# A change to a kernel

A Trainium2 kernel in raw Bass. Each change is traced through the code before it is run; then its result is given, and at the end why.

## The kernel

This version passes the check below. Parts that the changes do not touch are left out, as marked.

~~~python
import math
from contextlib import ExitStack
import concourse.bass as bass
from concourse import mybir
F32 = mybir.dt.float32
F32R = mybir.dt.float32r
BF16 = mybir.dt.bfloat16
I32 = mybir.dt.int32
ALU = mybir.AluOpType
ACT = mybir.ActivationFunctionType
AX = mybir.AxisListType
P = 128
# ... lines 13 to 15 left out
N = B * T
KB = D // P
TB = T // P
HALF = 512
HT = HALF // P
EPS = 1e-5
RSQRT_SEED = float(0x5F3759DF)
def memory(nc, ctx, stage):
    def sb(name, shape, dt=F32):
        return ctx.enter_context(nc.sbuf_tensor(f"{stage}_{name}", shape, dt))
    def ps(name, shape, dt=F32):
        return ctx.enter_context(nc.psum_tensor(f"{stage}_{name}", shape, dt))
# ... lines 28 to 32 left out
    def sem(name):
        semaphores.append(nc.alloc_semaphore(f"{stage}_{name}"))
        return semaphores[-1]
    return sb, ps, sem
def past(engine, sem, value):
    if not (isinstance(value, int) and value <= 0):
        engine.wait_ge(sem, value)
def half_of(rows, n):
    return rows.rearrange("(n t p) d -> n p t d", p=P, t=HT)[bass.ds(n, 1)].rearrange("a p t d -> p (a t) d")
def tile_of(rows, i):
    return rows.rearrange("(n p) d -> n p d", p=P)[bass.ds(i, 1)].rearrange("a p d -> p (a d)")
# ... lines 44 to 67 left out
def project_qkv(nc, x, Wqkv, bqkv, ffn_w1, ffn_w2, qk_parts, v_rows, w1T_parts, w2T_parts, w_mean):
# ... lines 69 to 72 left out
    ACC, RING = 4, 4
# ... lines 74 to 79 left out
    with ExitStack() as ctx:
        sb, ps, sem = memory(nc, ctx, "qkv")
# ... lines 82 to 96 left out
        ident = sb("ident", [P, P])
# ... lines 98 to 109 left out
        turned = ps("turned", [P, 2, HALF])
        acc = ps("acc", [P, ACC, HALF])
# ... lines 112 to 133 left out
        turned_ready = sem("turned_ready")
# ... lines 135 to 150 left out
        with nc.Block() as block:
# ... lines 152 to 234 left out
            def _(pe):
                pe.wait_ge(ident_step, 2)
                def turn(n, h):
                    pe.wait_ge(norm_ready, (n + 1) * HT)
                    for c in range(KB):
                        pe.wait_ge(xlo_ready, n * KB + c + 1)
                        for t in range(HT):
                            last = pe.transpose(turned[:, c % 2, t * P:(t + 1) * P],
                                                normed[:, h, t, c * P:(c + 1) * P], ident[:, :])
                        last.then_inc(turned_ready, 1)
# ... lines 245 to 248 left out
                def turn_group(n, m):
                    i = 2 * group_of(n) + m
                    pe.wait_ge(wq_rounded, i + 1)
                    for j in range(2):
                        past(pe, wq_copied, 2 * (i - 1) + j + 1)
                        bank = wq_turned[:, j].bitcast(BF16)
# ... lines 255 to 259 left out
                def products(n, h, weights):
                    for f in range(PER_HALF):
# ... lines 262 to 266 left out
                        bank = acc[:, f % ACC]
# ... lines 268 to 295 left out
            def _(act):
# ... lines 297 to 314 left out
                def pair(b, last, weights):
                    for h in range(2):
# ... lines 317 to 320 left out
                        for f in range(QF):
                            if late and f == LATE:
                                round_x(1, 1)
                            act.wait_ge(acc_read, ACC + n * PER_HALF + f + 1)
# ... lines 325 to 349 left out
            def _(dve):
                dve.sem_inc(acc_read, ACC)
# ... lines 352 to 372 left out
                def empty(n, f):
# ... lines 374 to 379 left out
                    else:
                        past(dve, v_stored[f - QF], n * 16)
                        dve.tensor_tensor(v_out[:, f - QF], acc[:, f % ACC], bias_v[:, :], ALU.add).then_inc(acc_read, 1)
                def mean_weights():
                    dve.wait_ge(wq_total, 1)
                    for m in range(2):
                        dve.tensor_reduce(w_sum[:, m:m + 1], wq_turned[:, 0, 4 * m:4 * m + 4], AX.X, ALU.add).then_inc(wq_step, 1)
# ... lines 387 to 398 left out
                def pair(b, last, weights):
                    for h in range(2):
# ... lines 401 to 404 left out
                        for f in range(PER_HALF):
# ... lines 406 to 410 left out
                            if f == (LATE if late else 1) and not last:
                                dve.wait_ge(turned_ready, (n + 1) * KB)
# ... lines 413 to 431 left out
def attend(nc, qk_parts, v_rows, o_parts):
    GH = P // DH
    QG = 2 * P
    JT = QG // P
    G = T // QG
    NG = HEADS // GH
    SLOPE = 2.0 ** -(2.0 ** -(math.log2(HEADS) - 3))
    PER_GROUP = GH * JT
    UNITS = G * PER_GROUP
    TURNS = B * HEADS // GH
    STACK = 3 * DH
    SPAN = 2 * T - P
    HB = TB // 2
    BIG = 3.0e38
    with ExitStack() as ctx:
        sb, ps, sem = memory(nc, ctx, "attend")
# ... lines 448 to 450 left out
        ident = sb("ident", [P, P])
# ... lines 452 to 466 left out
        turned = ps("turned", [P, 2, HB, P])
        out_acc = ps("out_acc", [P, 2 * QG])
# ... lines 469 to 481 left out
        turned_ready = [sem(f"turned_ready{x}") for x in range(2)]
# ... lines 483 to 488 left out
        out_ready = sem("out_ready")
# ... lines 490 to 509 left out
        with nc.Block() as block:
            @block.sync
            def _(sp):
                def body(turn):
                    first = isinstance(turn, int) and turn == 0
                    for h in range(GH):
                        if not first:
                            sp.wait_ge(scores_ready, turn * UNITS - PER_GROUP + JT * (h + 1))
# ... lines 518 to 530 left out
            def _(pool):
# ... lines 532 to 540 left out
                def tables(turn):
# ... lines 542 to 547 left out
                    for h in range(GH):
                        if not first:
                            pool.wait_ge(max_ready, turn * UNITS - PER_GROUP + JT * (h + 1))
# ... lines 551 to 568 left out
            def _(pe):
# ... lines 570 to 582 left out
                def turn_probs(turn, i):
                    u = turn * UNITS + i
                    pe.wait_ge(probs_ready, u + 1)
                    for x in range(2):
# ... lines 587 to 591 left out
                        last.then_inc(turned_ready[x], 1)
                def times_v(turn, qg, c):
                    group = turn * G + qg - 1
                    if c == 0:
                        for x in range(2):
                            pe.wait_ge(copied[x], (group + 1) * PER_GROUP)
                        if not (isinstance(group, int) and group == 0):
                            pe.wait_ge(out_ready, group)
# ... lines 600 to 634 left out
            def _(act):
                def exp(turn, i):
# ... lines 637 to 639 left out
                    if not (isinstance(u, int) and u < 2):
                        act.wait_ge(turned_ready[1], u - 1)
# ... lines 642 to 645 left out
                def copy(turn, i, x):
                    qg, h, j = split(i)
                    act.wait_ge(turned_ready[x], turn * UNITS + i + 1)
                    if i % PER_GROUP == 0 and exists(turn, qg, 2):
                        act.wait_ge(pv_step, (turn * G + qg - 1) * TB)
                    act.copy(probsT[:, qg % 2, x * HB:(x + 1) * HB, h, j * P:(j + 1) * P], turned[:, x]).then_inc(copied[x], 1)
                def round_out(turn, qg):
                    group = turn * G + qg - 2
                    act.wait_ge(out_ready, group + 1)
# ... lines 655 to 693 left out
            def _(dve):
# ... lines 695 to 707 left out
                def copy(turn, i):
                    qg, h, j = split(i)
                    dve.wait_ge(turned_ready[1], turn * UNITS + i + 1)
                    if i % PER_GROUP == 0 and exists(turn, qg, 2):
                        dve.wait_ge(pv_step, (turn * G + qg - 1) * TB)
                    dve.tensor_copy(probsT[:, qg % 2, HB:TB, h, j * P:(j + 1) * P], turned[:, 1]).then_inc(copied[1], 1)
                def before(turn, i):
                    qg, k = i // PER_GROUP, i % PER_GROUP
                    if k == 0 and exists(turn, qg, 2):
# ... lines 717 to 721 left out
                        dve.tensor_tensor(out_full[:, :], out_acc[:, 0:QG], rdenT[:, :], ALU.mult).then_inc(out_ready, 1)
# ... lines 723 to 745 left out
def mix_in(nc, x, ctx_rows, o_parts, Wout, bout, wq, bq, wk, bk, wv, bv, bo, x1_rows, emb_rows, expq_rows, ek_cols, ekv_cols, sum_cols, pos_bias, ewT_parts, e0_rows):
# ... lines 747 to 749 left out
    GROUP = 32
    STACK = 3 * GROUP
    assert NH == TB
    with ExitStack() as ctx:
        sb, ps, sem = memory(nc, ctx, "mix_in")
        NAMES = ("out", "k", "v", "q")
# ... lines 756 to 763 left out
        ident = sb("ident", [P, P])
# ... lines 765 to 792 left out
        turned = ps("turned", [P, 2, HALF])
        acc = ps("acc", [P, HT, HALF])
# ... lines 795 to 801 left out
        out_ready, k_ready, v_ready, q_ready = (sem(f"{m}_ready") for m in NAMES)
# ... lines 803 to 808 left out
        turned_ready = sem("turned_ready")
# ... lines 810 to 840 left out
        with nc.Block() as block:
            @block.sync
            def _(sp):
# ... lines 844 to 853 left out
                def store(n):
                    sp.wait_ge(norm_ready, (n + 1) * HT)
                    sp.dma_start(half_of(x1_rows, n), x1[:, :, :]).then_inc(x1_stored, 16)
                    for t in range(HT):
                        sp.wait_ge(bo_added, n * HT + t + 1)
                        sp.dma_start(tile_of(emb_rows, n * HT + t), emb_bo[:, t % 2]).then_inc(emb_stored[t % 2], 16)
# ... lines 860 to 879 left out
                def step(n, h, more, b):
# ... lines 881 to 890 left out
                    if h == 1:
                        for tile, cols, ready, stored in ((kT, ek_cols, ek_ready, ek_stored), (vT, ekv_cols, ekv_ready, ekv_stored)):
                            for c in range(KB):
                                sp.wait_ge(ready, b * KB + c + 1)
                                sp.dma_start(cols[bass.ds(b, 1), c].rearrange("a p t -> p (a t)"), tile[:, c]).then_inc(stored, 16)
# ... lines 896 to 959 left out
            def _(pe):
# ... lines 961 to 980 left out
                def turn(n, h):
                    pe.wait_ge(emb_ready, (n + 1) * HT)
                    for c in range(KB):
                        pe.wait_ge(elo_ready, n * KB + c + 1)
                        for t in range(HT):
                            last = pe.transpose(turned[:, c % 2, t * P:(t + 1) * P], emb[:, t, c * P:(c + 1) * P], ident[:, :])
                        last.then_inc(turned_ready, 1)
# ... lines 988 to 1015 left out
                def turn_band(t):
# ... lines 1017 to 1021 left out
                    pe.transpose(band_turned[0:STACK, ADJ * P:], e0_far[:, :], ident[:, :]).then_inc(band_turned_ready, 1)
# ... lines 1023 to 1027 left out
            def _(act):
# ... lines 1029 to 1034 left out
                def round_emb(n, h):
                    for c in range(KB):
                        act.wait_ge(turned_ready, n * KB + c + 1)
                        act.copy(eT_hi[:, c], turned[:, c % 2]).then_inc(ehi_ready, 1)
                def step(n, h, more, b):
# ... lines 1040 to 1057 left out
                    for t in range(HT):
# ... lines 1059 to 1063 left out
                        act.dma_start(tile_of(expq_rows, i), expq[:, t % 2]).then_inc(expq_stored[t % 2], 16)
# ... lines 1065 to 1074 left out
            def _(dve):
# ... lines 1076 to 1080 left out
                def residual_norm(n):
                    s0 = n * STEPS
                    past(dve, x1_stored, n * 16)
                    for t in range(HT):
                        i = n * HT + t
                        dve.wait_ge(x_biased, i + 1)
                        dve.wait_ge(out_ready, i + 1)
                        dve.tensor_tensor(x1[:, t], acc[:, t], x_in[:, t], ALU.add).then_inc(out_read, 1)
# ... lines 1089 to 1101 left out
                def sum_tiles(i, f, tile):
                    dve.tensor_reduce(sums[:, i, f], tile[:, f].rearrange("p (t j) -> p t j", t=TB), AX.X, ALU.add).then_inc(summed, 1)
# ... lines 1104 to 1108 left out
                def step(n, h, more, b):
                    dve.wait_ge(band_masked, 2 * (n + 1))
                    dve.tensor_reduce(band_max[:, n:n + 1], band[:, n % 2], AX.X, ALU.max, negate=True).then_inc(band_maxed, 1)
                    if more:
                        residual_norm(n + 1)
                    if h == 1:
                        for f in range(KB):
                            dve.wait_ge(k_read, n * KB + f + 1)
                            dve.tensor_reduce(neg_max[:, f:f + 1], kT[:, f], AX.X, ALU.max, negate=True).then_inc(max_ready, 1)
                    for t in range(HT):
# ... lines 1119 to 1121 left out
                        dve.tensor_tensor(q_full[:, t % 2], acc[:, t], bias_q[:, :], ALU.add).then_inc(q_read, 1)
# ... lines 1123 to 1138 left out
                    part = e0_stack[GROUP:2 * GROUP, n * P:(n + 1) * P]
                    dve.tensor_tensor(part, band_turned[GROUP:2 * GROUP, ADJ * P:], part.bitcast(F32), ALU.subtract).then_inc(ew_lo_ready, 1)
# ... lines 1141 to 1156 left out
def mix_out(nc, ewT_parts, e0_rows, wo, gamma, beta, emb_rows, expq_rows, ek_cols, ekv_cols, sum_cols, a_rows):
    ADJ = 3
    GROUP = 32
    STACK = 3 * GROUP
    CR = 4
    KINDS = ("den", "num", "out")
    ACC, LAG = 4, 2
    AHEAD = 2
    STEPS = 2 * HT + RSQRT_STEPS
    with ExitStack() as ctx:
        sb, ps, sem = memory(nc, ctx, "mix_out")
# ... lines 1168 to 1173 left out
        ident = sb("ident", [P, P])
# ... lines 1175 to 1196 left out
        turned = ps("turned", [P, 2, HALF])
        acc = ps("acc", [P, ACC, D])
# ... lines 1199 to 1207 left out
        cols_loaded = [sem(f"cols_loaded{i}") for i in range(CR)]
# ... lines 1209 to 1224 left out
        stored = [sem(f"stored{i}") for i in range(2)]
# ... lines 1226 to 1239 left out
        with nc.Block() as block:
            @block.sync
            def _(sp):
# ... lines 1243 to 1247 left out
                def load_block(b, t):
                    past(sp, e_turned, (b * TB + t - CR + 1) * 2)
                    for i, cols in enumerate((ek_cols, ekv_cols)):
                        sp.dma_start(cols_in[:, t % CR, i], cols[bass.ds(b, 1), :, :, t * P:(t + 1) * P].rearrange("a c p t -> p (a c) t"))\
                            .then_inc(cols_loaded[t % CR], 16)
# ... lines 1253 to 1256 left out
                def load_rows(b, t):
                    past(sp, read["den"], b * TB + t - 3)
                    sp.dma_start(expq_in[:, t % 4], tile_of(expq_rows, b * TB + t)).then_inc(expq_loaded[t % 4], 16)
                    past(sp, read["out"], b * TB + t - 3)
                    sp.dma_start(emb_in[:, t % 4], tile_of(emb_rows, b * TB + t)).then_inc(emb_loaded[t % 4], 16)
                def body(b, first, more):
                    for s in range(TB):
                        if s + CR < TB:
                            load_block(b, s + CR)
                        elif more:
                            load_block(b + 1, s + CR - TB)
# ... lines 1268 to 1275 left out
                for t in range(2, CR):
# ... lines 1277 to 1279 left out
                for t in range(CR - 1, TB):
# ... lines 1281 to 1283 left out
            def _(pool):
                pool.dma_start(gamma_row[:, :], row(gamma, 0, D)).then_inc(rows_loaded, 16)
                pool.dma_start(beta_row[:, :], row(beta, 0, D)).then_inc(rows_loaded, 16)
                identity(pool, ident[:, :], ident_step)
# ... lines 1288 to 1301 left out
                def scale_and_shift(b, h, tiles):
# ... lines 1303 to 1309 left out
                    if HT - 1 in tiles:
                        pool.wait_ge(shifted, (n + 1) * HT)
                        pool.sem_inc(wait_taken, 1)
                        pool.dma_start(half_of(a_rows, n), z[:, h]).then_inc(stored[h], 16)
# ... lines 1314 to 1336 left out
                pool.dma_start(half_of(a_rows, 2 * B - 1), z[:, 1]).then_inc(stored[1], 16)
                for h in range(2):
                    pool.wait_ge(stored[h], B * 16)
            @block.tensor
            def _(pe):
                pe.wait_ge(ident_step, 2)
                def turn_e(b, t, i):
                    pe.wait_ge(cols_loaded[t % CR], (b * (TB // CR) + t // CR + 1) * 32)
                    past(pe, e_hi_ready, (b * TB + t) * 2 + i)
                    for c in range(KB):
                        last = pe.transpose(turned[:, 1, c * P:(c + 1) * P], cols_in[:, t % CR, i, c], ident[:, :])
                    last.then_inc(e_turned, 1)
                def turn_sums(b):
                    pe.wait_ge(sums_copied, (b + 1) * 3)
                    past(pe, sums_split, b * 2)
                    for i in range(2):
                        for c in range(KB):
                            last = pe.transpose(sum_acc[0:STACK, i, c * P:(c + 1) * P],
                                                sums_wide[:, i, c].rearrange("p s g -> p (s g)"), ident[:, :])
                        last.then_inc(sums_turned, 1)
                def turn_y(b, t):
# ... lines 1358 to 1360 left out
                    for c in range(KB):
                        last = pe.transpose(turned[:, 0, c * P:(c + 1) * P], y[:, t % 4, c * P:(c + 1) * P], ident[:, :])
# ... lines 1363 to 1382 left out
                def free_bank(b, s, kind):
                    at = len(KINDS) * s + KINDS.index(kind)
                    back = at - ACC
                    if back // len(KINDS) >= TB and KINDS[back % len(KINDS)] != "out":
                        back -= ACC
                    before, step = KINDS[back % len(KINDS)], back // len(KINDS)
                    past(pe, read[before], b * TB + step - (LAG if before == "out" else 0) + 1)
                    return acc[:, at % ACC]
# ... lines 1391 to 1425 left out
            def _(act):
                def round_e(b, t, i):
# ... lines 1428 to 1430 left out
                    act.copy(e_full[:, i], turned[:, 1]).then_inc(e_full_ready, 1)
                    act.copy(e_hi[:, t, i], turned[:, 1]).then_inc(e_hi_ready, 1)
# ... lines 1433 to 1437 left out
                def round_y(b, t):
# ... lines 1439 to 1441 left out
                    act.copy(yT_hi[:, t % 2], turned[:, 0]).then_inc(y_hi_ready, 1)
# ... lines 1443 to 1463 left out
            def _(dve):
                def split_sums(b):
                    for i in range(2):
                        dve.wait_ge(sums_hi, b * 2 + i + 1)
                        part = sums[2 * GROUP:STACK, i]
                        dve.tensor_tensor(part, sum_acc[2 * GROUP:STACK, i], part.bitcast(F32), ALU.subtract).then_inc(sums_split, 1)
                def split_y(b, t):
                    dve.wait_ge(y_hi_ready, b * TB + t + 1)
                    dve.tensor_tensor(yT_lo[:, t % 2], turned[:, 0], yT_hi[:, t % 2].bitcast(F32), ALU.subtract).then_inc(y_lo_ready, 1)
                def divide(b, t):
# ... lines 1474 to 1477 left out
                    dve.scalar_tensor_tensor(out=recip[:, :], in0=expq_in[:, t % 4], scalar=1.0, in1=acc[:, bank_of("den", t)],
# ... lines 1479 to 1483 left out
                    dve.tensor_tensor(y[:, t % 4], acc[:, bank_of("num", t)], recip[:, :], ALU.mult).then_inc(read["num"], 1)
                def residual(b, t):
# ... lines 1486 to 1489 left out
                    if k == 0:
                        past(dve, stored[h], b * 16)
                    dve.wait_ge(emb_loaded[t % 4], (b * 2 + t // 4 + 1) * 16)
                    dve.wait_ge(ready["out"], i + 1)
                    dve.tensor_tensor(z[:, h, k], acc[:, bank_of("out", t)], emb_in[:, t % 4], ALU.add).then_inc(read["out"], 1)
# ... lines 1495 to 1536 left out
def cross_ffn(nc, w1, b1, w2, b2, gamma, beta, a_rows, x1_rows, w_mean, x2_rows, xq_parts, x_units):
    STEPS = 2 * HT + RSQRT_STEPS
    NH = 2 * B
    HB = HID // P
    LAG = 2
    RING = 2
# ... lines 1543 to 1549 left out
    with ExitStack() as ctx:
        sb, ps, sem = memory(nc, ctx, "cross_ffn")
# ... lines 1552 to 1559 left out
        ident = sb("ident", [P, P])
# ... lines 1561 to 1585 left out
        turned = ps("turned", [P, 2, HALF])
        h_acc = ps("h_acc", [P, 2, HALF])
        out_acc = ps("out_acc", [P, HT, D])
# ... lines 1589 to 1594 left out
        turned_ready = sem("turned_ready")
# ... lines 1596 to 1601 left out
        out_ready, out_read = sem("out_ready"), sem("out_read")
# ... lines 1603 to 1605 left out
        stored = sem("stored")
# ... lines 1607 to 1626 left out
        with nc.Block() as block:
            @block.sync
            def _(sp):
# ... lines 1630 to 1640 left out
                def store(n):
                    sp.wait_ge(x2_ready, (n + 1) * HT)
                    sp.dma_start(half_of(x2_rows, n), z[:, :, :]).then_inc(stored, 16)
# ... lines 1644 to 1665 left out
                sp.wait_ge(stored, NH * 16)
# ... lines 1667 to 1670 left out
            def _(pool):
# ... lines 1672 to 1675 left out
                identity(pool, ident[:, :], ident_step)
                pool.wait_ge(ident_step, 2)
                pool.tensor_copy(ident16[:, :], ident[:, :]).then_inc(ident16_ready, 1)
                pool.wait_ge(rows_loaded, 4 * 16)
                def step(n, h, more, b):
                    pool.wait_ge(turned_ready, (n + 1) * KB)
# ... lines 1682 to 1688 left out
            def _(pe):
                pe.wait_ge(ident_step, 2)
                def turn(n, h, b, blocks):
                    pe.wait_ge(a_loaded[h], (b + 1) * 16)
                    past(pe, xqT_ready, (n - 1) * HT)
                    for c in blocks:
                        pe.wait_ge(alo_ready, n * KB + c + 1)
                        for t in range(HT):
                            last = pe.transpose(turned[:, c % 2, t * P:(t + 1) * P], a_in[:, h, t, c * P:(c + 1) * P], ident[:, :])
                        last.then_inc(turned_ready, 1)
# ... lines 1699 to 1710 left out
                def w2_product(n, j):
# ... lines 1712 to 1714 left out
                    for t in range(HT):
                        if j == 0:
                            past(pe, out_read, (n - 1) * HT + t + 1)
                        hi, lo = (part[:, j % RING, t * P:(t + 1) * P] for part in (h_hi, h_lo))
                        pe.matmul(out_acc[:, t], hi, w2_hi[:, j], start=j == 0, stop=False)
                        pe.matmul(out_acc[:, t], hi, w2_lo[:, j], start=False, stop=False)
                        last = pe.matmul(out_acc[:, t], lo, w2_hi[:, j], start=False, stop=j == HB - 1)
                        if j == HB - 1:
                            last.then_inc(out_ready, 1)
                    if j < HB - 1:
                        last.then_inc(h_used, 1)
                def turn_x(n, t):
# ... lines 1727 to 1729 left out
                    bank = turned[:, t % 2].bitcast(BF16)
                    for c in range(KB):
                        last = pe.transpose(bank[:, c * P:(c + 1) * P], xq[:, t % 2, c * P:(c + 1) * P], ident16[:, :])
# ... lines 1733 to 1749 left out
            def _(act):
# ... lines 1751 to 1754 left out
                def round_a(n):
                    for c in range(KB):
                        act.wait_ge(turned_ready, n * KB + c + 1)
                        if c == 0:
                            past(act, h_ready, n * HB)
                        act.copy(aT_hi[:, c], turned[:, c % 2]).then_inc(ahi_ready, 1)
                def ring_free(n, j):
                    if j == RING - 1:
                        past(act, out_ready, n * HT)
# ... lines 1764 to 1767 left out
                def copy_x(n, t):
# ... lines 1769 to 1771 left out
                    act.copy(xqT[:, t % 2], turned[:, t % 2].bitcast(BF16)[:, 0:D]).then_inc(xqT_ready, 1)
# ... lines 1773 to 1794 left out
            def _(dve):
# ... lines 1796 to 1801 left out
                def split_a(n):
                    for c in range(KB):
                        dve.wait_ge(ahi_ready, n * KB + c + 1)
                        dve.tensor_tensor(aT_lo[:, c], turned[:, c % 2], aT_hi[:, c].bitcast(F32), ALU.subtract).then_inc(alo_ready, 1)
                def residual(n, h):
                    past(dve, stored, n * 16)
                    for t in range(HT):
                        i = n * HT + t
                        dve.wait_ge(a_biased, i + 1)
                        dve.wait_ge(out_ready, i + 1)
                        dve.tensor_tensor(z[:, t], out_acc[:, t], a_in[:, h, t], ALU.add).then_inc(out_read, 1)
# ... lines 1813 to 1843 left out
                def quantise_x(n, t):
# ... lines 1845 to 1849 left out
                    dve.tensor_reduce(x_max[:, t:t1], xn[:, :], AX.X, ALU.max, apply_absolute_value=True).then_inc(x_step, 1)
# ... lines 1851 to 1885 left out
                x_factors(NH - 1)
                for t in range(HT):
                    quantise_x(NH - 1, t)
def quantised_ffn(nc, w1T_parts, conv_w, conv_b, w2T_parts, w_mean, x2_rows, xq_parts, x_units, out_rows):
# ... lines 1890 to 1903 stand in the diff
        w2T = sb("w2T", [P, HB, D], BF16)
        h = sb("h", [P, 2, HB, HALF])
        hqT = sb("hqT", [P, 2, HB, HALF], BF16)
        ident = sb("ident", [P, P])
# ... lines 1908 to 1910 left out
        xqT = sb("xqT", [P, 2, TB, D], BF16)
        unit_row = sb("unit_row", [P, 2, T])
        edges = sb("edges", [P, 2, HB, 2])
# ... lines 1914 to 1921 stand in the diff
        h_unit = sb("h_unit", [P, 3, HT])
        diag = sb("diag", [P, HT, P])
        scale_row = sb("scale_row", [P, 2, HALF])
        h_scaled = sb("h_scaled", [P, 2, HALF])
        x2_in = sb("x2_in", [P, 4, D])
# ... lines 1927 to 1933 stand in the diff
        const_step = sem("const_step")
        ident_step = sem("ident_step")
        xq_loaded = [sem(f"xq_loaded{i}") for i in range(2)]
        unit_loaded = [sem(f"unit_loaded{i}") for i in range(2)]
        edges_ready, edges_done = sem("edges_ready"), sem("edges_done")
# ... lines 1939 to 1946 stand in the diff
        x2_loaded = [sem(f"x2_loaded{i}") for i in range(4)]
        stored = [sem(f"stored{i}") for i in range(2)]
        def block_at(s, lag):
            return s - lag if 0 <= s - lag < SLOTS else None
        def half_at(s, lag):
            u, f = divmod(s - lag, HB)
# ... lines 1953 to 1959 stand in the diff
        with nc.Block() as block:
            @block.sync
            def _(sp):
                def load_x(b):
# ... lines 1964 to 1966 left out
                    past(sp, y_ready, 2 * (b - 1) * HB)
# ... lines 1968 to 1972 left out
                sp.dma_start(w2T[:, :, :], w2T_parts.rearrange("f p n -> p f n")).then_inc(w_loaded[1], 16)
                for s in range(END):
                    u, f = divmod(s, HB)
                    if f == 2 and u % 2 == 0 and 0 < u < UNITS - 2:
                        load_x(u // 2 + 1)
                    j, part = product_at(s)
                    if part == 0:
                        past(sp, out_done, j - 3)
                        sp.dma_start(x2_in[:, j % 4], tile_of(x2_rows, j)).then_inc(x2_loaded[j % 4], 16)
                    j = finish_at(s - 1)
# ... lines 1983 to 1988 stand in the diff
            def _(pool):
                with nc.allow_non_contiguous_dma(reason="small convolution weights"):
                    pool.dma_start(taps[:, :, :], conv_w.rearrange("(c p) a k -> p c (a k)", p=P)).then_inc(small_loaded, 16)
# ... lines 1992 to 1996 left out
                identity(pool, ident[:, :], ident_step)
# ... lines 1998 to 2000 left out
                def add_right(i):
                    pool.wait_ge(right_ready, i + 1)
                    pool.wait_ge(left_added, i + 1)
                    pool.tensor_tensor(conv[:, i % CR], conv[:, i % CR], right_tap[:, i % 2], ALU.add).then_inc(right_added, 1)
                def scale_block(i):
                    u, f = divmod(i, HB)
                    pool.wait_ge(scale_row_ready, u + 1)
# ... lines 2008 to 2018 stand in the diff
                pe.wait_ge(ident_step, 2)
                def edge_products(b):
                    pe.wait_ge(xq_loaded[b % 2], (b // 2 + 1) * 16)
# ... lines 2022 to 2028 left out
                def block_product(i):
                    u, f = divmod(i, HB)
                    b, s = u // 2, u % 2
                    past(pe, y_ready, i - ACC + 1)
                    for c in range(KB):
# ... lines 2034 to 2045 stand in the diff
                    past(pe, scale_row_ready, u)
                    pe.matmul(spread[:, :], ones[:, :], diag[:, :, :].rearrange("p t n -> p (t n)"), start=True, stop=True)\
                      .then_inc(spread_ready, 1)
                def w2_product(j, part):
# ... lines 2050 to 2057 stand in the diff
                        last.then_inc(out_ready, 1)
                pe.wait_ge(w_loaded[0], 16)
                edge_products(0)
                pe.wait_ge(w_loaded[1], 16)
                for s in range(END):
                    if s < SLOTS:
                        block_product(s)
# ... lines 2065 to 2078 stand in the diff
                def silu(i):
# ... lines 2080 to 2086 stand in the diff
                    s = u % 2
                    act.wait_ge(edges_done, u // 2 + 1)
                    past(act, left_added, i - 1)
                    past(act, right_ready, i - 1)
                    edge = slice(HALF + 1, HALF + 2) if s == 0 else slice(0, 1)
                    act.copy(y[:, s, i % 2, edge], edges[:, u // 2 % 2, f, 1 - s:2 - s]).then_inc(y_edged, 1)
                def taps_of(i):
                    u, f = divmod(i, HB)
                    s = u % 2
                    act.wait_ge(y_ready, i + 1)
                    past(act, silu_done, i - CR + 1)
                    act.activation(conv[:, i % CR], y[:, s, i % 2, 1:HALF + 1], ACT.Identity, bias=conv_bias[:, f:f + 1],
                                   scale=taps[:, f, 1:2]).then_inc(centre_ready, 1)
                    past(act, right_added, i - 1)
                    act.wait_ge(y_edged, i + 1)
                    act.activation(right_tap[:, i % 2], y[:, s, i % 2, 2:HALF + 2], ACT.Identity, scale=taps[:, f, 2:3])\
                        .then_inc(right_ready, 1)
                for s in range(END):
# ... lines 2105 to 2111 stand in the diff
                    if u is not None:
                        act.wait_ge(spread_ready, u + 1)
                        past(act, h_scaled_ready, (u - 1) * HB)
                        act.copy(scale_row[:, u % 2], spread[:, :]).then_inc(scale_row_ready, 1)
            @block.vector
            def _(dve):
# ... lines 2118 to 2124 left out
                def dequantise(i):
                    u, f = divmod(i, HB)
# ... lines 2127 to 2132 left out
                    dve.tensor_tensor(y[:, s, i % 2, 1:HALF + 1], acc[:, i % ACC], unit_row[:, b % 2, s * HALF:(s + 1) * HALF], ALU.mult)\
                        .then_inc(y_ready, 1)
                def add_left(i):
                    u, f = divmod(i, HB)
                    dve.wait_ge(y_ready, i + 1)
                    dve.wait_ge(y_edged, i + 1)
                    dve.wait_ge(centre_ready, i + 1)
                    dve.scalar_tensor_tensor(out=conv[:, i % CR], in0=y[:, u % 2, i % 2, 0:HALF], scalar=taps[:, f, 0:1], in1=conv[:, i % CR],
# ... lines 2141 to 2160 stand in the diff
                    dve.reciprocal(h_inverse[:, :], h_max[:, :]).then_inc(scale_step, 1)
                    past(dve, out_done, (u - 2) * HT)
                    dve.tensor_scalar(h_unit[:, u % 3], h_max[:, :], w_mean[:, 1:2], 1.0 / LIMIT, ALU.mult, ALU.mult).then_inc(scale_step, 1)
                    dve.wait_ge(scale_step, base + 4)
                    dve.tensor_scalar(h_scale[:, :], h_inverse[:, :], LIMIT, None, ALU.mult).then_inc(scale_step, 1)
                    dve.wait_ge(scale_step, base + 5)
                    past(dve, spread_ready, u)
                    dve.tensor_tensor(diag[:, :, :], ident[:, :].unsqueeze(1).to_broadcast([P, HT, P]),
                                      h_scale[:, :].unsqueeze(2).to_broadcast([P, HT, P]), ALU.mult).then_inc(diag_ready, 1)
                def round_block(i):
                    u, f = divmod(i, HB)
                    dve.wait_ge(h_scaled_ready, i + 1)
                    if f == 0:
                        past(dve, out_ready, (u - 1) * HT)
                    dve.tensor_scalar(hqT[:, u % 2, f], h_scaled[:, i % 2], ROUND, -ROUND, ALU.add, ALU.add).then_inc(hq_ready, 1)
                def finish(j):
                    u, t = divmod(j, HT)
# ... lines 2178 to 2184 stand in the diff
                find_edges(0)
                for s in range(END):
                    if s < SLOTS:
                        dequantise(s)
# ... lines 2189 to 2201 stand in the diff
                    if j is not None:
# ... lines 2203 to 2208 stand in the diff
        return nc.dram_tensor(name, shape, dt, kind="Internal").ap()
    def rows(tensor):
        return tensor.rearrange("b t d -> (b t) d")
    qk_parts = dram("qk_parts", [2, B, KB, P, 2, T])
# ... lines 2213 to 2217 left out
    a_rows, x2_rows = dram("a_rows", [N, D]), dram("x2_rows", [N, D])
# ... lines 2219 to 2221 left out
    with ExitStack() as ctx:
# ... lines 2223 to 2228 left out
        cross_ffn(nc, xw1, xb1, xw2, xb2, gamma, beta, a_rows, x1_rows, w_mean, x2_rows, xq_parts, x_units)
        quantised_ffn(nc, w1T_parts, conv_w, conv_b, w2T_parts, w_mean, x2_rows, xq_parts, x_units, rows(out))
# ... lines 2231 to 2248 left out
~~~

## The check

Each version is built for the chip and then run in the instruction-level simulator with its race detector on. The run must end, and the outputs must be finite and agree with the reference within bounds. A version can fail by a data race, a semaphore race, a deadlock, NaN or inf, wrong values, a read of memory that it has not written, or a refusal by the build. The simulator fills memory that was never written with NaN and refuses most reads of bytes that still belong to an earlier tile.

## Change 1, to the kernel above

~~~diff
--- before.py
+++ after.py
@@ -1890,14 +1890,16 @@
     HB = HID // P
     ROUND = 1.5 * 2.0 ** 23
     LIMIT, FLOOR = 127.0, 1e-5
-    CR, ACC = 3, 3
+    CR, ACC = 4, 3
     UNITS = 2 * B
     SLOTS = UNITS * HB
     TILES = N // P
     SCALE_STEPS = 5
-    TURN_AT, SPREAD_AT, ROUND_AT = HB + 3, HB + 5, HB + 6
-    PRODUCT_AT = ROUND_AT + HB + 1
-    END = (UNITS - 1) * HB + PRODUCT_AT + HB + 2
+    SILU_AT, TURN_AT, MAX_AT = 3, 4, 5
+    SPREAD_AT, SCALE_AT, ROUND_AT = HB + 5, HB + 6, HB + 7
+    PRODUCT_AT = ROUND_AT + HB - 2
+    END = (UNITS - 1) * HB + ROUND_AT + HB
+    LAST = UNITS - 1
     with ExitStack() as ctx:
         sb, ps, sem = memory(nc, ctx, "quantised_ffn")
         w1T = sb("w1T", [P, KB, HID], BF16)
@@ -1914,8 +1916,7 @@
         y = sb("y", [P, 2, 2, HALF + 2])
         conv = sb("conv", [P, CR, HALF])
         right_tap = sb("right_tap", [P, 2, HALF])
-        group_max = sb("group_max", [P, 4, HALF])
-        col_max = sb("col_max", [P, HALF])
+        block_max = sb("block_max", [P, HT, HB])
         h_max = sb("h_max", [P, HT])
         h_inverse = sb("h_inverse", [P, HT])
         h_scale = sb("h_scale", [P, HT])
@@ -1927,7 +1928,7 @@
         out = sb("out", [P, 2, D])
         acc = ps("acc", [P, ACC, HALF])
         out_acc = ps("out_acc", [P, 2, D])
-        max_turned = ps("max_turned", [P, HT, P])
+        turned = ps("turned", [P, 2, HT, P])
         spread = ps("spread", [P, HALF])
         w_loaded = [sem(f"w_loaded{i}") for i in range(2)]
         small_loaded = sem("small_loaded")
@@ -1939,8 +1940,8 @@
         h_ready, y_edged, y_ready = sem("h_ready"), sem("y_edged"), sem("y_ready")
         centre_ready, right_ready = sem("centre_ready"), sem("right_ready")
         left_added, right_added = sem("left_added"), sem("right_added")
-        silu_done, maxed, col_max_ready = sem("silu_done"), sem("maxed"), sem("col_max_ready")
-        max_turned_ready, scale_step, diag_ready = sem("max_turned_ready"), sem("scale_step"), sem("diag_ready")
+        silu_done, turned_ready, maxed = sem("silu_done"), sem("turned_ready"), sem("maxed")
+        scale_step, diag_ready = sem("scale_step"), sem("diag_ready")
         spread_ready, scale_row_ready = sem("spread_ready"), sem("scale_row_ready")
         h_scaled_ready, hq_ready = sem("h_scaled_ready"), sem("hq_ready")
         out_ready, out_done = sem("out_ready"), sem("out_done")
@@ -1953,7 +1954,9 @@
             return u if f == 0 and 0 <= u < UNITS else None
         def product_at(s):
             u, f = divmod(s - PRODUCT_AT, HB)
-            return (u * HT + f // 4, f % 4) if 0 <= u < UNITS else (None, None)
+            return (u * HT + f // 4, f % 4) if 0 <= u < LAST else (None, None)
+        def last_bank(t):
+            return out_acc[:, t] if t < 2 else acc[:, t - 2]
         def finish_at(s):
             j, part = product_at(s - 1)
             return j if part == 3 else None
@@ -1983,6 +1986,13 @@
                     if j is not None:
                         sp.wait_ge(out_done, j + 1)
                         sp.dma_start(tile_of(out_rows, j), out[:, j % 2]).then_inc(stored[j % 2], 16)
+                for t in range(HT):
+                    past(sp, out_done, LAST * HT + t - 3)
+                    sp.dma_start(x2_in[:, t], tile_of(x2_rows, LAST * HT + t)).then_inc(x2_loaded[t], 16)
+                for t in range(HT):
+                    j = LAST * HT + t
+                    sp.wait_ge(out_done, j + 1)
+                    sp.dma_start(tile_of(out_rows, j), out[:, j % 2]).then_inc(stored[j % 2], 16)
                 for i in range(2):
                     sp.wait_ge(stored[i], TILES // 2 * 16)
             @block.gpsimd
@@ -2008,11 +2018,12 @@
                     past(pool, hq_ready, i - 1)
                     pool.tensor_tensor(h_scaled[:, i % 2], h[:, u % 2, f], scale_row[:, u % 2], ALU.mult).then_inc(h_scaled_ready, 1)
                 for s in range(END):
-                    if s < SLOTS:
-                        add_right(s)
-                    i = block_at(s, ROUND_AT)
+                    i = block_at(s, SCALE_AT)
                     if i is not None:
                         scale_block(i)
+                    i = block_at(s, 1)
+                    if i is not None:
+                        add_right(i)
             @block.tensor
             def _(pe):
                 pe.wait_ge(const_step, 6)
@@ -2034,12 +2045,13 @@
                         last = pe.matmul(acc[:, i % ACC], w1T[:, c, f * P:(f + 1) * P], xqT[:, b % 2, s * HT:(s + 1) * HT, c * P:(c + 1) * P],
                                          start=c == 0, stop=c == KB - 1)
                     last.then_inc(h_ready, 1)
-                def turn_max(u):
-                    pe.wait_ge(col_max_ready, u + 1)
-                    past(pe, scale_step, (u - 1) * SCALE_STEPS + 1)
-                    for t in range(HT):
-                        last = pe.transpose(max_turned[:, t], col_max[:, t * P:(t + 1) * P], ident[:, :])
-                    last.then_inc(max_turned_ready, 1)
+                def turn(i):
+                    u, f = divmod(i, HB)
+                    pe.wait_ge(silu_done, i + 1)
+                    past(pe, maxed, i - 1)
+                    for t in range(HT):
+                        last = pe.transpose(turned[:, i % 2, t], h[:, u % 2, f, t * P:(t + 1) * P], ident[:, :])
+                    last.then_inc(turned_ready, 1)
                 def spread_scale(u):
                     pe.wait_ge(diag_ready, u + 1)
                     pe.wait_ge(edges_done, min((u + 1) // 2 + 1, B))
@@ -2050,8 +2062,8 @@
                     u, t = divmod(j, HT)
                     if part == 0:
                         past(pe, out_done, j - 1)
-                        if t == 0:
-                            pe.wait_ge(hq_ready, (u + 1) * HB)
+                    if t == 0:
+                        pe.wait_ge(hq_ready, u * HB + 4 * part + 4)
                     for f in range(4 * part, 4 * part + 4):
                         last = pe.matmul(out_acc[:, j % 2], hqT[:, u % 2, f, t * P:(t + 1) * P], w2T[:, f], start=f == 0, stop=f == HB - 1)
                     if part == 3:
@@ -2065,14 +2077,23 @@
                     j, part = product_at(s)
                     if j is not None:
                         w2_product(j, part)
-                    u = half_at(s, TURN_AT)
-                    if u is not None:
-                        turn_max(u)
+                    i = block_at(s, TURN_AT)
+                    if i is not None:
+                        turn(i)
                     u = half_at(s, SPREAD_AT)
                     if u is not None:
                         spread_scale(u)
                     if s % (2 * HB) == HB + 8 and s // (2 * HB) + 1 < B:
                         edge_products(s // (2 * HB) + 1)
+                for t in range(2):
+                    past(pe, out_done, (LAST - 1) * HT + t + 3)
+                pe.wait_ge(y_ready, SLOTS)
+                for f in range(HB):
+                    pe.wait_ge(hq_ready, LAST * HB + f + 1)
+                    for t in range(HT):
+                        last = pe.matmul(last_bank(t), hqT[:, LAST % 2, f, t * P:(t + 1) * P], w2T[:, f], start=f == 0, stop=f == HB - 1)
+                        if f == HB - 1:
+                            last.then_inc(out_ready, 1)
             @block.scalar
             def _(act):
                 act.wait_ge(const_step, 6)
@@ -2080,7 +2101,7 @@
                     u, f = divmod(i, HB)
                     act.wait_ge(right_added, i + 1)
                     past(act, h_scaled_ready, i - 2 * HB + 1)
-                    past(act, maxed, (u - 2) * 4 + f // 4 + 1)
+                    past(act, turned_ready, i - 2 * HB + 1)
                     act.activation(h[:, u % 2, f], conv[:, i % CR], ACT.Silu).then_inc(silu_done, 1)
                 def set_edge(i):
                     u, f = divmod(i, HB)
@@ -2105,7 +2126,7 @@
                     if s < SLOTS:
                         set_edge(s)
                         taps_of(s)
-                    i = block_at(s, 2)
+                    i = block_at(s, SILU_AT)
                     if i is not None:
                         silu(i)
                     u = half_at(s, SPREAD_AT)
@@ -2141,20 +2162,14 @@
                                              op0=ALU.mult, op1=ALU.add).then_inc(left_added, 1)
                 def find_max(i):
                     u, f = divmod(i, HB)
-                    if f % 4 == 3:
-                        dve.wait_ge(silu_done, i + 1)
-                        past(dve, col_max_ready, u)
-                        dve.tensor_reduce(group_max[:, f // 4], h[:, u % 2, f - 3:f + 1].rearrange("p f t -> p t f"), AX.X, ALU.max,
-                                          apply_absolute_value=True).then_inc(maxed, 1)
-                    if f == HB - 1:
-                        dve.wait_ge(maxed, (u + 1) * 4)
-                        past(dve, max_turned_ready, u)
-                        dve.tensor_reduce(col_max[:, :], group_max[:, :, :].rearrange("p g t -> p t g"), AX.X, ALU.max).then_inc(col_max_ready, 1)
+                    dve.wait_ge(turned_ready, i + 1)
+                    past(dve, scale_step, (u - 1) * SCALE_STEPS + 1)
+                    dve.tensor_reduce(block_max[:, :, f], turned[:, i % 2], AX.X, ALU.max, apply_absolute_value=True).then_inc(maxed, 1)
                 def scales(u):
                     base = u * SCALE_STEPS
-                    dve.wait_ge(max_turned_ready, u + 1)
+                    dve.wait_ge(maxed, (u + 1) * HB)
                     past(dve, diag_ready, u)
-                    dve.tensor_reduce(h_max[:, :], max_turned[:, :, :], AX.X, ALU.max).then_inc(scale_step, 1)
+                    dve.tensor_reduce(h_max[:, :], block_max[:, :, :], AX.X, ALU.max).then_inc(scale_step, 1)
                     dve.wait_ge(scale_step, base + 1)
                     dve.tensor_scalar(h_max[:, :], h_max[:, :], FLOOR, None, ALU.max).then_inc(scale_step, 1)
                     dve.wait_ge(scale_step, base + 2)
@@ -2178,7 +2193,8 @@
                     dve.wait_ge(x2_loaded[j % 4], (j // 4 + 1) * 16)
                     past(dve, stored[j % 2], j // 2 * 16)
                     dve.wait_ge(out_ready, j + 1)
-                    dve.scalar_tensor_tensor(out=out[:, j % 2], in0=out_acc[:, j % 2], scalar=h_unit[:, u % 3, t:t + 1], in1=x2_in[:, j % 4],
+                    bank = last_bank(t) if u == LAST else out_acc[:, j % 2]
+                    dve.scalar_tensor_tensor(out=out[:, j % 2], in0=bank, scalar=h_unit[:, u % 3, t:t + 1], in1=x2_in[:, j % 4],
                                              op0=ALU.mult, op1=ALU.add).then_inc(out_done, 1)
                 dve.wait_ge(const_step, 6)
                 dve.wait_ge(ident_step, 2)
@@ -2189,13 +2205,13 @@
                     i = block_at(s, 1)
                     if i is not None:
                         add_left(i)
-                    i = block_at(s, ROUND_AT + 1)
+                    i = block_at(s, ROUND_AT)
                     if i is not None:
                         round_block(i)
-                    i = block_at(s, 3)
+                    i = block_at(s, MAX_AT)
                     if i is not None:
                         find_max(i)
-                    u = half_at(s, TURN_AT + 1)
+                    u = half_at(s, HB + MAX_AT - 1)
                     if u is not None:
                         scales(u)
                     j = finish_at(s)
@@ -2203,6 +2219,8 @@
                         finish(j)
                     if s % (2 * HB) == HB + 9 and s // (2 * HB) + 1 < B:
                         find_edges(s // (2 * HB) + 1)
+                for t in range(HT):
+                    finish(LAST * HT + t)
 def decoder_layer(nc, x, ctx_1024, attn_Wqkv, attn_bqkv, attn_Wout, attn_bout, wq, bq, wk, bk, wv, bv, wo, bo, pos_bias,
                   gamma, beta, xw1, xb1, xw2, xb2, w1, conv_w, conv_b, w2, out):
     def dram(name, shape, dt=F32):
~~~

### Trace

1. Hunks in order.
- Constants: `CR` becomes 4; `MAX_AT`, `SILU_AT`, `SCALE_AT` and `LAST` are new; `TURN_AT`, `PRODUCT_AT`, `ROUND_AT` and `END` move.
- SBUF: `group_max` and `col_max` go, `block_max` arrives.
- PSUM: `max_turned` (1 bank) becomes `turned` (2 banks).
- Semaphores: `maxed` is redefined, `turned_ready` is new, and `col_max_ready` and `max_turned_ready` go.
- `product_at` stops before unit `LAST`; `last_bank` is added.
- SP: a tail of loads and stores. Pool: scale first, `add_right` one slot late.
- PE: `turn` per block, a finer `hq_ready` wait, and a tail of products into `out_acc` and `acc`.
- ACT: `silu` at lag 3 with a `turned_ready` wait.
- DVE: `find_max` reads PSUM, `scales` and `finish` are altered, and a tail is added.

2. Space. The code fixes HT=4, and four parts of four blocks give HB=16. SBUF loses 8 KiB + 2 KiB and gains 2 KiB for `conv` plus 256 bytes, so it shrinks. The PSUM declarations are consecutive in the diff: `acc` 3, `out_acc` 2, `turned` 2×4×128×4 = 4 KiB = 2, `spread` 1. That is 8 banks, exactly the 8 that the Trainium skill's PSUM page gives. D equals 512, as the residual adds of [P, HALF] banks to D-wide rows show, so `last_bank(2)` = `acc[:, 0]` holds a tile.

3. Slot range. ROUND_AT=23, PRODUCT_AT=37, END=16·LAST+39. The last rounding is block SLOTS-1 at slot 16·LAST+15+23 = END-1. The last loop product is at 37+16(LAST-1)+15 = 16·LAST+36, its finish at +37 and its store at +38 = END-1. Nothing is cut off.

4. `turn` and `find_max`. Block 0 is turned in slot 4 and reduced in slot 5. PE waits `silu_done` i+1, then `past(pe, maxed, i - 1)`, so bank i%2 is rewritten only after block i-2 was reduced. Block 2 needs `maxed` 1, given in DVE slot 5; PE reaches it in slot 6. No bank is shared by a PE write and a DVE read. The reduce takes [P,4,128] to [P,4] with stride 16: lanes are tokens and the columns of `block_max` are blocks. VectorE may read PSUM, with one input only.

5. Could `block_max` be overwritten while `scales` reads it? `find_max` waits `scale_step` (u-1)·5+1, the count of the first reduce of unit u-1. That reduce is in slot 16u+4 and `find_max(16u)` in slot 16u+5, later on the same queue, so the wait can be met. In the other direction `dve.wait_ge(maxed, (u + 1) * HB)` orders the read after all sixteen writes; block 16u+15 is reduced in slot 16u+20, just before `scales(u)` in that slot's code.

6. `conv` with four slots. `taps_of(i)` waits `silu_done` i-3, which is `silu(i-4)`, run in ACT slot i-1, one slot earlier. For i=4 that is count 1, given in slot 3. `silu` itself waits `right_added` i+1.

7. `h` reuse. `silu(i)` waits for `turned_ready` i-31 and `h_scaled_ready` i-31: both readers of block i-32 have finished. The removed `maxed` wait protected a DVE read of `h` that no longer exists.

8. Does the Pool order close a cycle? Pool slot 16u+22 waits `scale_row_ready` u+1, from ACT slot 16u+21. That ACT slot's `taps_of(16u+21)` needs `right_added` 16u+20, hence `add_right(16u+19)`, Pool slot 16u+20. Its `silu(16u+18)` needs Pool slot 16u+19. Its copy needs `spread_ready` from PE slot 16u+21, which needs `diag_ready` from DVE slot 16u+20. That needs `turned_ready` 16u+16 from PE slot 16u+19 and ACT slot 16u+18. All point backward. `scale_block(i)` also needs `hq_ready` i-1, round i-2 in DVE slot i+21, against Pool slot i+22. Round i is in DVE slot i+23, after Pool slot i+22. The ring opens every time.

9. Products starting before all rounding is done. For t=0, part p at PE slot 16u+37+p waits `hq_ready` 16u+4p+4, whose last block is rounded in DVE slot 16u+26+4p. For p=3 that is DVE slot 38 against PE slot 40, and DVE slot 38 needs nothing from PE slots 39 or 40. Later t values have no wait, but PE has already passed 16u+16 in program order at t=0, part 3. For reuse, round(16u), in slot 16u+23, waits `out_ready` (u-1)·4, and unit u-2's last product is in slot 16u+20.

10. Spread and edges. SPREAD_AT is still 21, and the edge products at slots 24, 56 and so on keep their places. Unit 1 at slot 37 needs `edges_done` 2, given at slot 25; unit 3 at slot 69 needs 3, given at slot 57 (with B large enough). The bodies of `edge_products` and `find_edges` are left out.

11. PE tail. `out_acc[:, 0]` was last used by tile (LAST-1)·4+2, and the t=0 wait is (LAST-1)·4+3; for t=1 it is +4. `y_ready` SLOTS means DVE has read every `acc` block, so `acc[:, 0]` and `acc[:, 1]` are free. Do four interleaved groups clear each other's bits? The Trainium skill's PSUM page makes a start flag clear one bank; these are four banks, and each starts once at f=0. `hq_ready` LAST·16+f+1 covers each `hqT` block. Each bank's last product increments `out_ready`, and matmuls complete in program order by the tensor engine page, so LAST·4+t+1 means bank t is complete.

12. DVE and SP tails. DVE calls `finish(LAST*HT+t)` after every loop finish and round, so the counts PE awaits arrive first. `bank` selects the same `last_bank(t)`. `h_unit[:, LAST % 3]` was written in `scales(LAST)`, which itself waited `base + 4`. Its reuse wait, `out_done` (u-2)·4, is satisfied by slot 16u+5, before 16u+20. SP loads `x2_in[:, t]` after `out_done` LAST·4+t-3, at most LAST·4: all loop finishes, before any store wait. The four load semaphores are distinct. The j%4=t mapping holds because LAST·4 is a multiple of 4. Stores alternate `stored[j % 2]`, and `finish` waits j//2·16, so one DMA per semaphore is in flight and the final TILES//2·16 is reached.

13. Names. No printed line still uses `col_max`, `group_max` or `max_turned`; `LAST` and `last_bank` are defined before use. The maximum is the same set of absolute values, merely reduced in another order, and product order over f is unchanged, so values should match.

14. Weighing. No fault was found. The riskiest new access is the PE tail writing `acc[:, 0:2]` and `out_acc`, closed by `pe.wait_ge(y_ready, SLOTS)` and the two `out_done` waits; next is the two-bank `turned`, closed by the `maxed` i-1 wait. The forecast is a pass, with the unseen edge code as the remaining uncertainty.

Verdict before the run: it passes the check (chance of passing: 89 in 100).

### Result

The version passed the check. It also gave the right result on a Trainium2 chip.

## Why change 1 passed

A near version deadlocked:

~~~text
DeadlockException: Deadlock detected!
simulate(): machine quiescent with 38 timeline(s) still parked — deadlock:
  core 0 I-20276: parked on SemWait { wait: SyncWait { sync_type: semaphore, id: 128, ant_name: Some("quantised_ffn_out_done"), wait_mode: sem_ge_imm, wait_value: Some(26), wait_reg: None }, receive_overhead_ns: 0 }
  core 0 I-21069: parked on SemWait { wait: SyncWait { sync_type: semaphore, id: 126, ant_name: Some("quantised_ffn_hq_ready"), wait_mode: sem_ge_imm, wait_value: Some(120), wait_reg: None }, receive_overhead_ns: 35 }
[cut]
~~~

From that version to this one:

~~~diff
--- before.py
+++ after.py
@@ -1983,12 +1983,11 @@
                         past(sp, out_done, j - 3)
                         sp.dma_start(x2_in[:, j % 4], tile_of(x2_rows, j)).then_inc(x2_loaded[j % 4], 16)
-                    if s == END - HB:
-                        for t in range(HT):
-                            past(sp, out_done, LAST * HT + t - 3)
-                            sp.dma_start(x2_in[:, t], tile_of(x2_rows, LAST * HT + t)).then_inc(x2_loaded[t], 16)
                     j = finish_at(s - 1)
                     if j is not None:
                         sp.wait_ge(out_done, j + 1)
                         sp.dma_start(tile_of(out_rows, j), out[:, j % 2]).then_inc(stored[j % 2], 16)
+                for t in range(HT):
+                    past(sp, out_done, LAST * HT + t - 3)
+                    sp.dma_start(x2_in[:, t], tile_of(x2_rows, LAST * HT + t)).then_inc(x2_loaded[t], 16)
                 for t in range(HT):
                     j = LAST * HT + t
~~~

The riskiest place is the order of SP's queue around the last four `x2_in` loads. `past(sp, out_done, LAST * HT + t - 3)` needs up to LAST·4 tiles finished. `finish(j)` itself waits for `x2_loaded[j % 4]` and for `stored[j % 2]`, both fed by SP. After the loop, SP has already issued every earlier load and store (the last store is in slot END-1), so those waits can be met.

The near version put the waits inside the loop at `s == END - HB`, slot 16·LAST+23. B is not printed; LAST=7 fits the message. In slot 135 SP had issued the load of tile 24 (slot 133), but that of tile 25 falls in slot 137. So `finish(25)` cannot run and `out_done` stays at 25. The wait for 25 passes and t=1 waits for 26: the message's value. PE's tile 27 also waits for 26, so I-20276 is likely one of the two.

DVE stops at `finish(25)` in slot 141, after rounding block 118: `hq_ready` is 119. I-21069, wanting 120, is likely Pool's `scale_block(121)`.

The rule comes from the code: a queue may not wait for a count whose producers need that queue's later instructions.

The trace in hindsight. The forecast was right. Steps 3 and 12 together decided it: the last store falls in slot END-1, and the tail loads wait for "all loop finishes, before any store wait". Neither states that the loop's earlier loads must already be issued, which is what the near version broke, and step 14 ranked other accesses as riskiest. Step 2's D=512 leans on shapes partly left out, and step 10 left the edge bodies unread; the passing result settles both doubts for this check, and the chip gave the right result too.

To carry over. When loads that wait on a consumer's count move within an in-order queue, list what that consumer still needs from the same queue and check that all of it is issued before the wait.
